# A change to a kernel

A Trainium2 kernel in Tile. Each change is traced through the code before it is run; then its result is given, and at the end why.

## The inputs

From the reference program:

~~~python
kernel_name = 'mk_adaln_attn_ffn_d2_seqx_r4_9a46e1'
~~~

The reference program's inputs, by name, type and shape:

~~~text
x: float32 [8, 512, 256]
cond_512: float32 [8, 128]
itok_BxS_0_999: int32 [8, 512]
itok_BxS_0_4: int32 [8, 512]
cond_64: float32 [8, 64]
fside_Bx32_0: float32 [8, 32]
mask_BxS_ik0: int32 [8, 512]
L0_cond_k_aff_w: float32 [256, 128]
L0_cond_k_aff_b: float32 [256]
L0_cond_k_w: float32 [256, 256]
L0_cond_k_b: float32 [256]
L0_cond_o_aff_w: float32 [256, 128]
L0_cond_o_aff_b: float32 [256]
L0_cond_o_w: float32 [256, 256]
L0_cond_o_b: float32 [256]
L0_attn_w_qkv: float32 [768, 256]
L0_attn_b_qkv: float32 [768]
L0_attn_w1_write: float32 [64, 256]
L0_attn_w2_write: float32 [64, 256]
L0_attn_w1_read: float32 [64, 256]
L0_attn_w2_read: float32 [64, 256]
L0_attn_w_out: float32 [256, 256]
L0_attn_b_out: float32 [256]
L0_attn_decay_logits: float32 [16]
L0_attn_bias_scale: float32 [16]
L0_cond2_pw_g: float32 [250, 256]
L0_cond2_pw_b: float32 [250, 256]
L0_cond2_cp_g: float32 [5, 256]
L0_cond2_cp_b: float32 [5, 256]
L0_cond2_tm_g: float32 [5, 256]
L0_cond2_tm_b: float32 [5, 256]
L0_cond2_ms_g: float32 [3, 256]
L0_cond2_ms_b: float32 [3, 256]
L0_cond2_mem_W1: float32 [128, 256]
L0_cond2_mem_b1: float32 [256]
L0_cond2_mem_W2: float32 [256, 256]
L0_cond2_mem_b2: float32 [256]
L0_cond2_mem_g: float32 [256]
L0_cond2_mem_be: float32 [256]
L0_cond2_noi_W1: float32 [64, 256]
L0_cond2_noi_b1: float32 [256]
L0_cond2_noi_W2: float32 [256, 256]
L0_cond2_noi_b2: float32 [256]
L0_cond2_noi_g: float32 [256]
L0_cond2_noi_be: float32 [256]
L0_cond2_res_W1: float32 [32, 256]
L0_cond2_res_b1: float32 [256]
L0_cond2_res_W2: float32 [256, 256]
L0_cond2_res_b2: float32 [256]
L0_cond2_res_g: float32 [256]
L0_cond2_res_be: float32 [256]
L0_cond2_int_W1: float32 [1536, 256]
L0_cond2_int_b1: float32 [256]
L0_cond2_int_W2: float32 [256, 256]
L0_cond2_int_b2: float32 [256]
L0_cond2_int_g: float32 [256]
L0_cond2_int_be: float32 [256]
L0_cond2_aw: float32 [6]
L0_ffn_Wr: float32 [256, 8]
L0_ffn_br: float32 [8]
L0_ffn_W1: float32 [8, 256, 1024]
L0_ffn_b1: float32 [8, 1024]
L0_ffn_W2: float32 [8, 1024, 256]
L0_ffn_b2: float32 [8, 256]
L1_cond_down_project: float32 [256, 64]
L1_cond_down_gamma: float32 [128, 64]
L1_cond_down_beta: float32 [128, 64]
L1_cond_up_project: float32 [64, 256]
L1_cond_up_gamma: float32 [128, 256]
L1_cond_up_beta: float32 [128, 256]
L1_attn_Wq: float32 [256, 256]
L1_attn_bq: float32 [256]
L1_attn_Wk: float32 [256, 256]
L1_attn_bk: float32 [256]
L1_attn_Wv: float32 [256, 256]
L1_attn_bv: float32 [256]
L1_attn_Wo: float32 [256, 256]
L1_attn_bo: float32 [256]
L1_attn_orf: float32 [64, 16]
L1_cond2_W_dec: float32 [128, 7710]
L1_cond2_b_dec: float32 [7710]
L1_cond2_V: float32 [30, 256]
L1_ffn_weight_q: int8 [256, 256]
L1_ffn_weight_scale: float32 [256]
L1_ffn_bias: float32 [256]
~~~

## The kernel

This version passes the check below. Parts that the changes do not touch are left out, as marked.

~~~python
import itertools
from contextlib import ExitStack
import numpy as np
import concourse.bass as bass
import concourse.tile as tile
from concourse import mybir
from concourse._compat import with_exitstack
from concourse.masks import make_identity
F32 = mybir.dt.float32
BF16 = mybir.dt.bfloat16
I32 = mybir.dt.int32
I8 = mybir.dt.int8
# ... lines 13 to 15 left out
P = 128
NB = 8
S = 512
NT = 4
D = 256
H = 16
# ... lines 22 to 33 left out
def tile_kernel(ctx: ExitStack, tc: tile.TileContext, t, out):
# ... lines 35 to 37 left out
    def pool(ctx, name, bufs=1, side="left", space=None):
        kw = {} if space is None else dict(space=space)
        return ctx.enter_context(tc.tile_pool(name=name, bufs=bufs, side=side, reuse_waits="tile", **kw))
    PSUM = bass.MemoryType.PSUM
    pinned = [None]
    def pin(ins):
        if pinned[0] is not None:
            tc.add_manual_dep(ins.ins, pinned[0].ins.name,
                              mybir.DependencyInfo(mybir.DependencyClass.NoSync,
                                                   mybir.DependencyReason.DATA),
                              reason="order of products")
# ... lines 49 to 61 left out
    def load(pool, name, shape, view=None, dt=F32):
        w = pool.tile(shape, dt, tag="w_" + name, name="w_" + name)
        nc.sync.dma_start(out=w, in_=t[name] if view is None else view)
# ... lines 65 to 84 left out
    def stage_a1(ctx):
        cp = pool(ctx, "a1c")
        wk = pool(ctx, "a1w", 2)
        xp = pool(ctx, "a1x", 1, "right")
        ps_mm = pool(ctx, "a1mm", 2, space=PSUM)
        ps_qk = pool(ctx, "a1qk", 4, space=PSUM)
# ... lines 91 to 98 left out
        kaff = load(xp, "ck_affT", [P, D])
        kaffb = load(xp, "ck_affb", [P, 2])
        kwT = load(xp, "ck_wT", [P, 2, D], rows(t["ck_wT"], 2))
        kb = load(xp, "ck_b", [P, 2])
        xT0 = load_xT(0)
        oaff = load(xp, "co_affT", [P, D])
        oaffb = load(xp, "co_affb", [P, 2])
        owT = load(xp, "co_wT", [P, 2, D], rows(t["co_wT"], 2))
        ob = load(xp, "co_b", [P, 2])
        dlp = load(xp, "dlp", [P, 4])
        bsp = load(xp, "bsp", [P, 4])
# ... lines 110 to 112 left out
        def style(nm, aff, affb, wT):
            st = xp.tile([P, 2, NB], F32, tag="st_" + nm, name="st_" + nm)
# ... lines 115 to 119 left out
            yield st
# ... lines 121 to 126 left out
            for oc in range(2):
                for c in range(2):
                    nc.tensor.matmul(ps[:, oc * NB:(oc + 1) * NB], w2[:, c, oc * P:(oc + 1) * P], st2[:, c],
# ... lines 130 to 132 left out
            yield dm
# ... lines 134 to 144 left out
        NU, NSL = 2, 8
# ... lines 146 to 149 left out
        rawv = raw.rearrange("p h (g t) -> p g h t", t=4)
        e5 = xp.tile([P, 2], F32, tag="e5", name="e5")
        nc.vector.tensor_reduce(e5[:, 0:1], eq[:, 0:4], AX.X, ALU.add)
        nc.vector.tensor_reduce(e5[:, 1:2], eq[:, 8:8 + NSL], AX.X, ALU.add)
        othL = xp.tile([P, 32, 4], BF16, tag="othL", name="othL")
        othR = xp.tile([P, P, 4], BF16, tag="othR", name="othR")
        nc.vector.tensor_scalar(othL, eq[:, 0:4].unsqueeze(1).to_broadcast([P, 32, 4]), e5[:, 0:1], 1e30,
                                ALU.subtract, ALU.mult)
        nc.vector.tensor_copy(othR, eq[:, 0:4].unsqueeze(1).to_broadcast([P, P, 4]))
        othLf = othL.rearrange("p n t -> p (n t)")
        othRf = othR.rearrange("p n t -> p (n t)")
        both = xp.tile([P, 16, 4], BF16, tag="both", name="both")
        nc.vector.tensor_scalar(both, othL[:, 0:16], e5[:, 1:2], None, ALU.add)
        bothf = both.rearrange("p n t -> p (n t)")
        pick = xp.tile([P, NSL, 64], BF16, tag="pick", name="pick")
        nc.vector.tensor_tensor(pick, othRf.rearrange("p (s q) -> p s q", q=64),
                                eq[:, 8:8 + NSL].unsqueeze(2).to_broadcast([P, NSL, 64]), ALU.add)
        nmk = xp.tile([P, NT, 32], BF16, tag="nmk", name="nmk")
        nc.vector.memset(nmk, 0.0)
        nc.vector.memset(nmk[:, :, 0:4], 1.0)
        identb = cp.tile([P, P], BF16, tag="identb", name="identb")
        nc.vector.tensor_copy(identb, ident)
        g16 = [slice(32 * j, 32 * j + 16) for j in range(NT)]
        g32 = [slice(32 * j, 32 * j + 32) for j in range(NT)]
        h64 = [slice(64 * a, 64 * a + 64) for a in range(2)]
        ys = []
        for i in range(2):
            y = xp.tile([P, 2, 1 + S], F32, tag=f"y{i}", name=f"y{i}")
            nc.vector.memset(y[:, :, 0:1], 0.0)
            ys.append(y)
# ... lines 180 to 186 stand in the diff
                self.wm = scaled(b, "wm", kwT, st_k) if b else wm0
            def keys(self, oc):
                b = self.b
                if oc == 0:
                    self.kxF = xp.tile([P, 2, S], F32, tag="big", bufs=2, name=f"kxF{b}")
                ps = mm("kx_ps")
                for c in range(2):
                    pmm(ps, self.wm[:, c, oc * P:(oc + 1) * P], self.xT[:, c], start=c == 0, stop=c == 1)
                nc.scalar.activation(self.kxF[:, oc], ps, AF.Identity, bias=kb[:, oc:oc + 1], scale=dmk[:, oc, b:b + 1])
                if oc == 1:
                    kxd = dr.tile([D, S], F32, tag="kxd", name=f"kxd{b}")
                    ond = self.ond = dr.tile([D, S], F32, tag="ond", name=f"ond{b}")
                    nc.sync.dma_start(out=rows(kxd, 2), in_=self.kxF)
                    self.kxv = kxd.rearrange("(h d) s -> d h s", d=DH)
                    self.onv = ond.rearrange("(h d) s -> d h s", d=DH)
            def raws(self, u):
                for j in range(NT):
                    lo = j * P + u * 64
                    nc.sync.dma_start(out=raw[g16[j]], in_=self.kxv[:, :, lo:lo + 64])
            def spread(self, u):
                T = self.T[u] = xp.tile([P, 2 * NSL, 64], F32, tag="T", bufs=2, name="T")
                Tb = self.Tb[u] = xp.tile([P, 2 * NSL, 64], BF16, tag="Tb", bufs=1, name="Tb")
                nc.scalar.copy(T.rearrange("p g (h t) -> p g h t", t=4), rawv)
                nc.gpsimd.tensor_copy(Tb, T)
            def turned(self, u):
                T = self.T[u]
                Vt = self.Vt[u] = xp.tile([P, NSL, P], F32, tag="Vt", bufs=2, name="Vt")
                for half in range(2):
                    ps = mm("Vt_ps")
# ... lines 216 to 239 stand in the diff
                MT = xp.tile([P, P], BF16, tag="MT", bufs=2, name="MT")
                nc.scalar.copy(MT, pst)
                C = self.C[u] = []
                for a in range(2):
# ... lines 244 to 256 stand in the diff
                if a == 0:
                    self.on = xp.tile([P, H * 64], F32, tag="on", bufs=1, name="on").rearrange("p (h n) -> p h n", h=H)
                on, Vt, E = self.on, self.Vt[u], self.E
                ps = mm("ko_ps")
                for sl in range(NSL):
                    for j in range(NT):
                        pmm(ps[g32[j], sl * 64:(sl + 1) * 64], Vt[h64[a], sl, g32[j]],
                            E[j][h64[a], sl * 64:(sl + 1) * 64], start=sl == 0, stop=sl == NSL - 1)
                z = xp.tile([P, S], F32, tag="z", bufs=1, name="z")
                nc.vector.transpose(z, ps)
                zv = z.rearrange("p (n x) -> p n x", x=32)
                rz = xp.tile([P, 16], F32, tag="rz", bufs=2, name="rz")
                nc.vector.reciprocal(rz, zv[:, :, 16])
                nc.vector.tensor_tensor(zv[:, :, 0:DH], zv[:, :, 0:DH],
                                        rz.unsqueeze(2).to_broadcast([P, 16, DH]), ALU.mult)
                z2 = xp.tile([P, S], F32, tag="z2", bufs=1, name="z2")
                nc.vector.transpose(z2, z)
                nc.gpsimd.tensor_copy(on.rearrange("p h (s a t) -> p s a h t", a=2, t=4)[:, :, a],
                                      z2.rearrange("p (s h t) -> p s h t", s=NSL, t=4))
                if a == 1:
                    for j in range(NT):
                        lo = j * P + u * 64
                        nc.sync.dma_start(out=self.onv[:, :, lo:lo + 64], in_=on[g16[j]])
            def back(self):
                b = self.b
                self.oT = xp.tile([P, 2, S], F32, tag="big", bufs=2, name=f"oT{b}")
                nc.sync.dma_start(out=self.oT, in_=rows(self.ond, 2))
                self.wo = scaled(b, "wo", owT, st_o)
            def result(self, oc):
                b = self.b
                ps = mm("y_ps")
                for c in range(2):
# ... lines 289 to 295 stand in the diff
                conds[b] = Cond(b)
            return conds[b]
        c0, c1 = cond(0), cond(1)
        c0.load()
        c0.keys(0)
        c0.keys(1)
        c0.raws(0)
        c1.load()
        c1.keys(0)
        c1.keys(1)
        wB = load(xp, "wvl", [P, 2, 512], rows(t["wvl"], 2))
        bv = bc(cp, "bv", D)
        wqp = load(xp, "wqp", [P, 2, 512], rows(t["wqp"], 2))
        wkp = load(xp, "wkp", [P, 2, 512], rows(t["wkp"], 2))
        bqp = load(xp, "bqp", [P, 4])
        bkp = load(xp, "bkp", [P, 4])
        bout = bc(cp, "bout", D)
        wout = load(cp, "wout", [P, 2, D], rows(t["wout"], 2))
        for i, nm in enumerate(("pid", "cid", "mid")):
            nc.sync.dma_start(out=ids[:, i], in_=t[nm])
        nc.vector.tensor_scalar(ids[:, 1], ids[:, 1], NMS, None, ALU.mult)
        nc.vector.tensor_tensor(ids[:, 1], ids[:, 1], ids[:, 2], ALU.add)
        nc.vector.tensor_scalar(bqp, bqp, DH ** -0.5, None, ALU.mult)
        def ln_sigmoid(name, l, n):
            o = cp.tile([P, n], F32, tag=name, name=name)
            sp = wk.tile([P, H], F32, tag="sp", name="sp")[:, :n]
            nc.scalar.activation(sp, l, AF.Abs)
            nc.scalar.activation(sp, sp, AF.Exp, scale=-1.0)
            nc.scalar.activation(sp, sp, AF.Ln, bias=1.0)
# ... lines 325 to 345 left out
        ramps = xp.tile([P, NT * 2 * H, 6], F32, tag="L", name="ramps", bufs=1).rearrange("p n e -> p (n e)")
# ... lines 347 to 355 left out
        def decays():
# ... lines 357 to 364 left out
            yield
            for h in range(H):
                nc.scalar.activation(wt[:, h], dif, AF.Exp, scale=lnd[:, h:h + 1])
                if h == 7:
                    yield
            nc.gpsimd.affine_select(wt, wt, pattern=[[0, H], [1, P]], compare_op=ALU.is_gt,
                                    fill=0.0, base=0, channel_multiplier=-1)
            yield
        lines = []
        for i in range(2):
            sl = xp.tile([P, NT, 4, 32], F32, tag=f"ln{i}", name=f"ln{i}")
            nc.gpsimd.memset(sl, 0.0)
            lines.append(sl)
        vones = []
        for i in range(2):
# ... lines 380 to 382 left out
            vones.append(v1)
        above = cp.tile([P, NT * P], BF16, tag="above", name="above")
# ... lines 385 to 391 left out
        for i in range(2):
            nm = cp.tile([P, NT, 4, 32], BF16, tag=f"nm{i}", name=f"nm{i}")
            nc.gpsimd.memset(nm, 0.0)
            nmaxs.append(nm)
        maxs = []
        for i in range(2):
            mx = cp.tile([P, 4, 16], F32, tag=f"mx{i}", name=f"mx{i}")
            nc.gpsimd.memset(mx, -3e38)
            maxs.append(mx)
        def points(b):
            y = ys[b % 2]
            v1 = vones[b % 2]
            pts = xp.tile([P, 2, NT * 2 * H, 4], F32, tag="big", bufs=2, name="pts")
            for j in range(NT):
                lo = 1 + j * P
                psb = mm("vl_ps")
                for c in range(2):
                    pmm(psb[:, :448], y[:, c, lo:lo + P], wB[:, c, :448], start=c == 0, stop=c == 1)
                for c in range(2):
                    pmm(psb[:, 448:], y[:, c, lo - 1:lo - 1 + P], wB[:, c, 448:], start=c == 0, stop=c == 1)
                nc.vector.tensor_tensor(v1[:, j, :, 0:DH],
                                        psb[:, :D].rearrange("p (h d) -> p h d", d=DH),
                                        bv.rearrange("p (h d) -> p h d", d=DH), ALU.add)
                nc.scalar.copy(pts[:, :, j * 2 * H:(j + 1) * 2 * H],
                               psb[:, D:].rearrange("p (a h d) -> p a h d", a=2, d=4))
                if j < NT - 1:
                    yield
            p2, p1 = pts[:, 0], pts[:, 1]
            NL = NT * 2 * H
            L = xp.tile([P, NL, 6], F32, tag="L", name="L", bufs=1)
            M = xp.tile([P, H * 64], F32, tag="on", name="M", bufs=1)[:, :NL * 6].rearrange("p (n e) -> p n e", e=6)
            def products(eng, o, u, v, part):
                if part == 0:
                    eng.tensor_tensor(o[:, :, 0:3], u[:, :, 0:1].to_broadcast([P, NL, 3]), v[:, :, 1:4], ALU.mult)
# ... lines 426 to 437 stand in the diff
            nrm = xp.tile([P, NL], F32, tag="nrm", name="nrm", bufs=1)
            nc.vector.tensor_reduce(nrm, M, AX.X, ALU.add)
            yield
            nc.scalar.activation(nrm, nrm, AF.Sqrt)
            nc.vector.tensor_scalar(nrm, nrm, 1e-12, None, ALU.max)
            nc.vector.reciprocal(nrm, nrm)
            units[b] = L.rearrange("p (t h) e -> p t h e", t=NT), nrm.rearrange("p (t h) -> p t h", t=NT)
            yield
        def tables(b, g):
            y = ys[b % 2]
            L, nrm = units[b]
            new = lambda nm, n=S: wk.tile([P, n], F32, tag=nm, name=nm, bufs=3)
            qt0, qts, ktc, kts, kt1 = tabs[b, g] = \
                new("qt0"), new("qts"), new("ktc"), new("kts"), new("kt1", P)
            gs = slice(g * P, (g + 1) * P)
            for w, q in ((wqp, True), (wkp, False)):
                sl = lines[0 if q else 1]
                hs = slice((0 if q else H) + g * 4, (0 if q else H) + g * 4 + 4)
                for j in range(NT):
                    l6 = L[:, j, hs]
                    nc.gpsimd.tensor_tensor(sl[:, j, :, 16:22], l6 if q else rev6(l6),
                                            nrm[:, j, hs].unsqueeze(2).to_broadcast([P, 4, 6]), ALU.mult)
                ps = mm("qt_ps" if q else "kt_ps")
                for c in range(2):
                    pmm(ps, w[:, c, gs], y[:, c, 1:1 + S], start=c == 0, stop=False)
                for j in range(NT):
                    pmm(ps[:, j * P:(j + 1) * P], sl[:, j].rearrange("p h e -> p (h e)"), ident,
                        start=False, stop=j == NT - 1)
                if q:
                    nc.scalar.activation(qt0, ps, AF.Identity, bias=bqp[:, g:g + 1], scale=sq[:, g:g + 1])
                    for dst, src, n in ((0, 1, 2), (3, 3, 1)):
                        nc.gpsimd.tensor_tensor(
                            qts[:, dst * P:(dst + n) * P].rearrange("p (j q) -> p j q", q=P),
                            qt0[:, src * P:(src + n) * P].rearrange("p (j q) -> p j q", q=P),
                            fq[:, g].unsqueeze(1).to_broadcast([P, n, P]), ALU.mult)
                    nc.scalar.activation(qts[:, 2 * P:3 * P], qts[:, 3 * P:], AF.Copy, scale=far[:, g:g + 1])
                else:
                    nc.vector.scalar_tensor_tensor(
                        kts.rearrange("p (j k) -> p j k", k=P), ps.rearrange("p (j k) -> p j k", k=P),
                        bkp[:, g:g + 1], fk[:, g].unsqueeze(1).to_broadcast([P, NT, P]), ALU.add, ALU.mult)
                    nc.scalar.activation(ktc, ps, AF.Copy, scale=isline)
                    nc.scalar.activation(kt1, kts[:, 0:P], AF.Copy, scale=far[:, g:g + 1])
                yield
        class RowShift:
            def __init__(self, hg, tabs):
# ... lines 483 to 487 left out
                self.mx = maxs[hg % 2]
                self.nm = nmaxs[hg % 2]
            def first(self, gs):
                q, k, mx = self.q, self.k, self.mx
                r16 = {g: slice(32 * g, 32 * g + 16) for g in gs}
                tl = lambda j: slice(j * P, (j + 1) * P)
                bank = lambda nm: {g: ps_qk.tile([P, S], F32, tag="qk", name=nm) for g in gs}
# ... lines 495 to 500 left out
                for g in gs:
                    nc.vector.tensor_reduce(mx[:, g, 0:4], d[g].rearrange("p (j k) -> p j k", k=P), AX.X, ALU.max)
# ... lines 503 to 505 left out
                for g in gs:
                    nc.vector.tensor_reduce(mx[:, g, 7:8], o[g][:, :3 * P], AX.X, ALU.max)
            def second(self, gs):
                q, k, mx = self.q, self.k, self.mx
                r16 = {g: slice(32 * g, 32 * g + 16) for g in gs}
                tl = lambda j: slice(j * P, (j + 1) * P)
                o = {g: ps_qk.tile([P, S], F32, tag="qk", name="mx_m") for g in gs}
                for g in gs:
                    pmm(o[g][:, 0:P], q[r16[g], tl(1)], k[r16[g], 0:P], start=True, stop=False)
                for g in gs:
                    pmm(o[g][:, P:3 * P], q[r16[g], tl(2)], k[r16[g], 0:2 * P], start=False, stop=True)
                for g in gs:
                    nc.vector.tensor_reduce(mx[:, g, 5:14:4],
                                            o[g][:, :3 * P].rearrange("p (j k) -> p j k", k=P), AX.X, ALU.max)
            def done(self):
                nm, mx = self.nm, self.mx
                nc.vector.tensor_tensor(mx[:, :, 6], mx[:, :, 9], mx[:, :, 13], ALU.max)
                nc.vector.tensor_tensor(mx[:, :, 0:4], mx[:, :, 0:4], mx[:, :, 4:8], ALU.max)
                nc.vector.tensor_scalar(nm[:, :, :, 0], mx[:, :, 0:4].rearrange("p g j -> p j g"), -1.0, None,
                                        ALU.mult)
                ps = ps_mm.tile([P, S], BF16, tag="mm", name="nm_t")
                for j in range(NT):
                    ptr(ps[:, j * P:(j + 1) * P], nm[:, j].rearrange("p g e -> p (g e)"), identb)
                mt = wk.tile([P, S], BF16, tag="mt", name="mt")
                nc.scalar.copy(mt, ps)
                return mt
# ... lines 532 to 539 left out
        class Heads:
            def __init__(self, b, hg, tabs, AO, mt):
                self.b, self.hg, self.tabs, self.AO, self.mt = b, hg, tabs, AO, mt
# ... lines 543 to 554 left out
            def scores(self, gs):
                qt0, qts, ktc, kts, kt1 = self.tabs
                kw = dict(skip_group_check=True, start=False)
                return [[((self.d[g], onesb[r32[g]], self.mt[r32[g]]), dict(stop=False, **kw)) for g in gs]] + \
                    [[((self.d[g][:, tl(k)], kts[r16[g], tl(k)], qt0[r16[g], tl(k)]), dict(stop=k == 3, **kw))
                      for g in gs] for k in range(NT)]
            def weights(self, gs):
                for g in gs:
                    e = self.ed[g] = wk.tile([P, NT, P], F32, tag="ed", name="ed", bufs=6)
                    nc.scalar.activation(e.rearrange("p k q -> p (k q)"), self.d.pop(g), AF.Exp)
                    zeroed.append(nc.gpsimd.affine_select(
                        e, e, pattern=[[0, NT], [1, P]], compare_op=ALU.is_ge, fill=0.0, base=0,
                        channel_multiplier=-1))
            def left(self, gs, part):
                qt0, qts, ktc, kts, kt1 = self.tabs
                mt = self.mt
                o = self.o = {g: ps_qk.tile([P, S], F32, tag="qk", name=f"o{part}") for g in gs}
                if part == 0:
                    return [
                        [((o[g][:, 0:3 * P], onesb[r32[g]], mt[r32[g], P:]), dict(start=True, stop=False)) for g in gs],
                        [((o[g][:, 0:P], kts[r32[g], 0:P], qts[r32[g], 0:P]), dict(start=False, stop=False)) for g in gs],
                        [((o[g][:, P:3 * P], kt1[r32[g], :], qts[r32[g], P:3 * P]), dict(start=False, stop=True)) for g in gs]]
                return [
                    [((o[g][:, 0:2 * P], onesb[r32[g]], mt[r32[g], 2 * P:]), dict(start=True, stop=False)) for g in gs],
                    [((o[g][:, 2 * P:3 * P], onesb[r32[g]], mt[r32[g], 3 * P:]), dict(start=False, stop=False)) for g in gs],
                    [((o[g][:, 0:2 * P], kts[r32[g], P:2 * P], qts[r32[g], P:3 * P]), dict(start=False, stop=False)) for g in gs],
                    [((o[g][:, 2 * P:3 * P], kts[r32[g], 2 * P:3 * P], qts[r32[g], 3 * P:]), dict(start=False, stop=True)) for g in gs]]
            def left_weights(self, gs, part):
                for g in gs:
                    e = self.eo[g, part] = wk.tile([P, 3 * P], F32, tag="eo", name="eo", bufs=10)
                    nc.scalar.activation(e, self.o[g][:, :3 * P], AF.Exp)
            def values(self):
                v1 = vones[self.b % 2]
                av = ps_qk.tile([P, S], F32, tag="qk", name="av")
# ... lines 589 to 613 left out
            xr = wk.tile([P, NT, D], F32, tag="xr", name=f"xr{b}", bufs=1)
# ... lines 615 to 618 left out
        def finish(b, AO, xr):
# ... lines 620 to 625 left out
            yield
            for j in range(NT):
# ... lines 628 to 631 left out
                if j == 1:
                    yield
            stored.append(nc.sync.dma_start(out=rows(x1d[b], NT), in_=xr))
            yield
        def states():
# ... lines 637 to 642 left out
            w1 = xp.tile([P, 4, D], F32, tag="Vt", name="mw1", bufs=2)
            vec = [raw.rearrange("p h n -> p (h n)")[:NB].rearrange("p (i f) -> p i f", f=D),
                   xp.tile([P, 4, D], F32, tag="on", bufs=1, name="mvec")[:NB],
                   xp.tile([P, 4, D], F32, tag="T", bufs=2, name="mvec")[:NB]]
# ... lines 647 to 651 left out
            for u, (nm, k, src) in enumerate(zip(names, rows_in, ("sT", "c64T", "fsT"))):
# ... lines 653 to 656 left out
                w2.append(w)
                for i, q in enumerate(("_b2", "_g", "_be")):
                    nc.sync.dma_start(out=vec[u][:, i], in_=t[nm + q].partition_broadcast(NB))
            iwa = xp.tile([P, 4, D], F32, tag="T", bufs=2, name="iwa")
            iwb = xp.tile([P, 4, D], F32, tag="Vt", bufs=2, name="iwb")
            nc.sync.dma_start(out=iwa, in_=rows(t["int_W1"], 12)[:, 4:8])
            nc.sync.dma_start(out=iwb[:, 0:2], in_=rows(t["int_W1"], 12)[:, 8:10])
            for _ in range(6):
                yield
# ... lines 666 to 677 left out
            yield
# ... lines 679 to 687 left out
            yield
# ... lines 689 to 695 left out
            yield
            stat = layernorm_stats(wk, [vec[u][:, 0] for u in range(3)], NB)
            for u in range(3):
                nc.vector.tensor_scalar(vec[u][:, 0], vec[u][:, 0], *stat[u], ALU.subtract, ALU.mult)
                nc.vector.tensor_tensor(vec[u][:, 0], vec[u][:, 0], vec[u][:, 1], ALU.mult)
                nc.vector.tensor_tensor(vec[u][:, 0], vec[u][:, 0], vec[u][:, 2], ALU.add)
            yield
            yield
            ps = mm("mt_ps")
            for q in range(6):
                ptr(ps[:, q * NB:(q + 1) * NB], vec[q // 2][:, 0, (q % 2) * P:(q % 2 + 1) * P], ident[:NB, :NB])
            nc.vector.tensor_copy(vT.rearrange("p q b -> p (q b)"), ps[:, :6 * NB])
            yield
            ps = mm("bi_ps")
            for fc in range(2):
                for q in range(6):
                    w = (iwa[:, q] if q < 4 else iwb[:, q - 4])
                    pmm(ps[:, fc * NB:(fc + 1) * NB], w[:, fc * P:(fc + 1) * P], vT[:, q], start=q == 0, stop=q == 5)
            for fc in range(2):
                nc.vector.tensor_scalar(biasT[:, fc], ps[:, fc * NB:(fc + 1) * NB], ib1[:, fc:fc + 1], None, ALU.add)
            yield
        A, B = (0, 1), (2, 3)
        units, tabs = {}, {}
        steps = [(b, g) for b in range(NB) for g in range(4)]
        def take(gen, n=1):
            for _ in range(n):
                next(gen, None)
        order = [(c0, 0), (c0, 1), (c1, 0), (c1, 1)]
        decay = decays()
        point = points(0)
        def front(k):
            c, u = order[k]
# ... lines 728 to 771 stand in the diff
        point = end = none
        def places(b, g):
# ... lines 774 to 780 stand in the diff
            of_n = lambda name, *a: (lambda: getattr(n, name)(*a))
            of_m = lambda name, *a: (lambda: getattr(m, name)(*a))
            of_y = lambda name, *a: (lambda: getattr(y, name)(*a))
            pt = lambda: take(point)
# ... lines 785 to 827 stand in the diff
            if g == 0:
                AO = wk.tile([P, NT, D], F32, tag="AO", name=f"AO{b}")
                point = points(b + 1) if b + 1 < NB else none
            h = Heads(b, g, tabs.pop((b, g)), AO, mt)
            if g == 3:
                h.xr = residual(b)
            table = tables(*steps[i + 2]) if i + 2 < len(steps) else none
            shift = RowShift((g + 1) % 4, tabs[steps[i + 1]]) if i + 1 < len(steps) else None
            due = places(b, g)
            def place(k):
                for call in due[k]:
                    call()
            together(h.incidence(A), last.left(B, 0) if last else ())
# ... lines 841 to 879 stand in the diff
            last.left_weights(B, part)
        last.values()
        last.gather()
        take(end, 9)
        take(finish(last.b, last.AO, last.xr), 9)
        take(state, 99)
    with ExitStack() as sub:
        stage_a1(sub)
    glob = pool(ctx, "glob2", 1, "right")
    xres = glob.tile([P, NTILE, D], F32, tag="xres", name="xres")
    def load_x(b):
        nc.sync.dma_start(out=xres[:, b * NT:(b + 1) * NT], in_=rows(x1d[b], NT))
    gates = glob.tile([P, 2, NTILE], F32, tag="gates", name="gates")
    yrow = glob.tile([P, 2, NTILE], I32, tag="yrow", name="yrow")
    ysc = [dram.tile([NE * CAP, D], F32, tag=f"ysc{b}", name=f"ysc{b}") for b in range(NB)]
    usc = dram.tile([NB, KF, D + 1], F32, tag="usc", name="usc")
    moe = ctx.enter_context(ExitStack())
    mp2 = pool(moe, "moe2")
    bufT = mp2.tile([P, 2, NE, NB, CAP], F32, tag="bufT", name="bufT")
    lg = mp2.tile([P, NTILE, NE], F32, tag="lg", name="lg")
    top = mp2.tile([P, 2, NTILE], F32, tag="top", name="top")
    keep = mp2.tile([P, 2, NTILE], F32, tag="keep", name="keep")
    def stage_a2(ctx):
        gp = pool(ctx, "a2g", 4, "right")
        up = pool(ctx, "a2u", 2, "right")
        cp = pool(ctx, "a2c")
        wk = pool(ctx, "a2w", 2)
        ps_t = pool(ctx, "a2t", 3, space=PSUM)
        ps_h = pool(ctx, "a2h", 1, space=PSUM)
        ps_o = pool(ctx, "a2o", 2, space=PSUM)
        ps_d = pool(ctx, "a2d", 2, space=PSUM)
        NU = NTILE // 2
        U2 = range(2)
        got = {}
        def gather(u):
            got[u] = [[gp.tile([P, w, D], F32, tag=f"g{k}", name=f"g{k}_{n}") for k, w in enumerate((2, 6))]
                      for n in (2 * u, 2 * u + 1)]
            for k, nm in enumerate(("tab_pw", "tab_cm")):
                for i in U2:
                    n = 2 * u + i
                    yield nc.gpsimd.indirect_dma_start(
# ... lines 921 to 923 left out
        for ins, after in zip(itertools.chain(gather(0), gather(1)), zeroed[-9:-1]):
            tc.add_manual_dep(ins.ins, after.ins.name,
                              mybir.DependencyInfo(mybir.DependencyClass.NoSync, mybir.DependencyReason.DATA),
                              reason="order of gathers")
# ... lines 928 to 933 left out
        iw2 = load(cp, "int_W2", [P, 2, D], rows(t["int_W2"], 2))
# ... lines 935 to 937 left out
        wr = load(cp, "Wr", [P, 2, NE], rows(t["Wr"], 2))
# ... lines 939 to 958 left out
        slot = cp.tile([P, NS], F32, tag="slot", name="slot")
        nc.gpsimd.iota(slot, pattern=[[1, NS]], base=1, channel_multiplier=0,
                       allow_small_or_imprecise_dtypes=True)
# ... lines 962 to 971 left out
        cats, hids, xcs, xh_, hh_, ss_, tt_, xct_, sels, hots = ({} for _ in range(10))
        def turn(u, i):
# ... lines 974 to 976 left out
            js = slice(i * P, (i + 1) * P)
            for h, pair in enumerate(((xres[:, n], ss_.pop(n)), (hh_.pop(n), tt_.pop(n)))):
# ... lines 979 to 981 left out
                nc.scalar.copy(cats[u][:, 4 * h:4 * h + 4, js], ps)
# ... lines 983 to 1014 left out
        def choose(b):
            G = [P, NT, NE]
# ... lines 1017 to 1032 left out
            M = new("M", G)
            nc.vector.tensor_tensor(M, oh[:, 0], oh[:, 1], ALU.add)
            sels[b] = oh, e, M
        def places(b):
            oh, e, M = sels[b]
# ... lines 1038 to 1040 left out
            pmm(pf, tri, M.rearrange("p j e -> p (j e)"), start=True, stop=False)
            for j in range(NT - 1):
                n = NT - 1 - j
                pmm(pf[:, (j + 1) * NE:].rearrange("p (j e) -> p j e", e=NE), ones,
                    M[:, j].unsqueeze(1).to_broadcast([P, n, NE]), start=False, stop=j == NT - 2)
# ... lines 1046 to 1059 left out
        def one_hot(b, js):
            sd = sels[b]
            for j in js:
# ... lines 1063 to 1113 left out
        for it in range(1, NU + 7):
            ok = lambda d: it - d if 0 <= it - d < NU else None
            u, v, w, y, z = (ok(d) for d in range(5))
            if u is not None and u < LEAD:
                u = None
            ahead = gather(it + 1) if LEAD <= it + 1 < NU else None
            if u is None and ahead:
                for _ in ahead:
                    pass
            mv = up.tile([P, 4, 2], F32, tag="mv", name="mv", bufs=4)
            if u is not None:
                bn(mv, [xres[:, 2 * u + i] for i in U2], 0)
            if v is not None:
                turn(v, 0)
            if y is not None:
# ... lines 1129 to 1133 left out
            lo, hi = (0 if u is not None else 2), (4 if y is not None else 2)
            if lo < hi:
                rs = inverse(mv, lo, hi)
            if u is not None:
                normalize((u,), rs, negated_means(mv, rs, 2), ahead)
            if w is not None:
                layer1(w, 0)
            if y is not None:
# ... lines 1142 to 1145 left out
            if u is not None:
                mv2, rs2 = pathway((u,))
            if z is not None:
                logits_turn(z)
            if v is not None:
# ... lines 1151 to 1156 left out
            if w is not None:
                layer1(w, 1)
                silu(w)
            if u is not None:
                compartment((u,), mv2, rs2)
            if z is not None:
# ... lines 1163 to 1171 left out
        G = [P, NTILE, NE]
# ... lines 1173 to 1186 left out
    def fetch(b, i):
# ... lines 1188 to 1190 left out
        yq[n, k] = cr.tile([P, D], F32, tag=f"yg{i}", name=f"yg{i}_{b}", bufs=2 if i < 4 else 1)
# ... lines 1192 to 1198 left out
    def load_c():
        dgb = load(cr, "dgb", [P, 128])
        ugb = load(cr, "ugb", [P, 512])
        dp = load(cr, "dp", [P, 2, 64], rows(t["dp"], 2))
        up = load(cr, "up", [64, D])
        wq = load(cr, "WqT", [P, 2, D], rows(t["WqT"], 2))
        wk_ = load(cr, "WkT", [P, 2, D], rows(t["WkT"], 2))
        wv = load(cr, "WvT", [P, 2, D], rows(t["WvT"], 2))
        wo = load(cr, "WoT", [P, 2, D], rows(t["WoT"], 2))
        bq = load(cr, "bq", [P, 2])
        bk = load(cr, "bk", [P, 2])
# ... lines 1210 to 1217 left out
    def stage_b(ctx):
# ... lines 1219 to 1233 left out
        b1 = load(wp, "b1", [P, NE, 8])
# ... lines 1235 to 1283 left out
    def stage_c(ctx):
# ... lines 1285 to 1295 left out
        V = load(cp, "V", [KF, D])
        wq8 = load(cp, "wq8", [P, 2, D // 4], rows(t["wq8"], 2), dt=I32).bitcast(I8)
# ... lines 1298 to 1317 left out
        for i in range(2):
            kv = cp.tile([P, 2, 2, 4, 32], F32, tag=f"kv{i}", name=f"kv{i}")
            nc.gpsimd.memset(kv, 0.0)
            kvs.append(kv)
            vts.append(cp.tile([P, NT, D], F32, tag=f"cv{i}", name=f"cv{i}"))
# ... lines 1323 to 1330 left out
        def combine(b, js=range(NT)):
            for n in (b * NT + j for j in js):
# ... lines 1333 to 1335 left out
        class Front:
# ... lines 1337 to 1371 left out
            def project(self, nm):
                w, bias = (wq, bq) if nm == "q" else (wk_, bk)
                u = wk.tile([P, 2, S], F32, tag=nm + "T", name=nm + "T")
# ... lines 1375 to 1386 left out
            def values(self, js):
                v1 = vts[self.b % 2]
                for j in js:
# ... lines 1390 to 1393 left out
            def kfeatures(self, c):
# ... lines 1395 to 1398 left out
                for j in range(NT):
                    js = slice(j * P, (j + 1) * P)
                    for r in range(4):
                        pmm(ps[r][:, js], kT[R4[r], c, js], bdf[R4[r]], start=j == 0, stop=False)
                    for r in range(4):
                        pmm(ps[r][:, js], kT2[R4[r], c, js], bnf[R4[r]], start=False, stop=j == 3)
# ... lines 1405 to 1436 left out
            def keyvalues_turned(self):
# ... lines 1438 to 1441 left out
                pt = ps.rearrange("p (u e) -> p u e", e=32)
                kvf = kv.rearrange("p u c r e -> p (u c r) e")
                nc.vector.tensor_copy(kvf[0:64, :, 0:16], pt[0:64, :, 0:16])
                nc.scalar.copy(kvf[64:128, :, 16:32], pt[64:128, :, 16:32])
# ... lines 1446 to 1451 left out
                at = self.at = wk.tile([P, 2, S], F32, tag="at", name="at")
# ... lines 1453 to 1467 left out
            def out(self, js):
                for j in js:
                    n = self.b * NT + j
                    ps = small("wo_ps")
                    for c in range(2):
                        pmm(ps[:, :D], self.at[:, c, j * P:(j + 1) * P], wo[:, c], start=c == 0, stop=c == 1)
                    nc.vector.tensor_tensor(xres[:, n], xres[:, n], ps[:, :D], ALU.add)
# ... lines 1475 to 1587 left out
def pack(i):
    f = lambda a: np.ascontiguousarray(a)
    col = lambda a: f(a.reshape(-1, P).T)
# ... lines 1591 to 1593 left out
    d["x"], d["xT"] = f(x), f(x.T)
    d["sT"] = f(i["cond_512"].T)
    p = "L0_cond_"
    d["ck_affT"], d["ck_affb"] = f(i[p + "k_aff_w"].T), col(i[p + "k_aff_b"])
    d["ck_wT"], d["ck_b"] = f(i[p + "k_w"].T), col(i[p + "k_b"])
    d["co_affT"], d["co_affb"] = f(i[p + "o_aff_w"].T), col(i[p + "o_aff_b"])
    d["co_wT"], d["co_b"] = f(i[p + "o_w"].T), col(i[p + "o_b"])
# ... lines 1601 to 1606 left out
    d["wqp"], d["wkp"] = slots(w[:D].T), slots(w[D:2 * D].T)
# ... lines 1608 to 1611 left out
    d["wvl"] = f(np.concatenate([w[2 * D:], i[p + "w2_read"], i[p + "w2_write"],
                                 i[p + "w1_read"], i[p + "w1_write"]], 0).T)
    d["bv"] = f(b[2 * D:])
    d["wout"], d["bout"] = f(i[p + "w_out"].T), i[p + "b_out"]
    d["dl"] = i[p + "decay_logits"]
    ids = lambda a: f(a.reshape(-1, P).T)
    d["pid"], d["cid"], d["mid"] = ids(i["itok_BxS_0_999"]), ids(i["itok_BxS_0_4"]), ids(i["mask_BxS_ik0"])
    d["c64T"], d["fsT"] = f(i["cond_64"].T), f(i["fside_Bx32_0"].T)
# ... lines 1620 to 1640 left out
    for q in "qkvo":
        d[f"W{q}T"] = f(i[p + "W" + q].T)
    d["bq"], d["bk"] = col(i[p + "bq"]), col(i[p + "bk"])
    d["bv1"], d["bo"] = i[p + "bv"], i[p + "bo"]
    d["orfT"] = f(i[p + "orf"].T)
    p = "L1_cond2_"
    d["W_dec"] = f(i[p + "W_dec"].reshape(P, D + 1, KF).transpose(0, 2, 1))
    d["b_dec"] = f(i[p + "b_dec"].reshape(D + 1, KF).T)
    d["V"] = i[p + "V"]
    p = "L1_ffn_"
    d["wq8"] = f(i[p + "weight_q"].T).view(np.int32)
# ... lines 1652 to 1667 left out
~~~

## The check

Each version is built for the chip and then run in the instruction-level simulator with its race detector on. The run must end, and the outputs must be finite and agree with the reference within bounds. A version can fail by a data race, a semaphore race, a deadlock, NaN or inf, wrong values, a read of memory that it has not written, or a refusal by the build. The simulator fills memory that was never written with NaN and refuses most reads of bytes that still belong to an earlier tile. Tile gives a tile its slot at its first write; tiles of one tag take their slots in the order in which the code first writes them, while other ready work may be reordered; a deadlock over slots is found when the kernel is built.

## Change 1, to the kernel above

~~~diff
--- before.py
+++ after.py
@@ -180,7 +180,7 @@
         class Cond:
             def __init__(self, b):
                 self.b = b
-                self.T, self.Tb, self.Vt, self.mx, self.C, self.E = {}, {}, {}, {}, {}, {}
+                self.T, self.Tb, self.Vt, self.C, self.E = {}, {}, {}, {}, {}
             def load(self):
                 b = self.b
                 self.xT = load_xT(b) if b else xT0
@@ -216,24 +216,21 @@
                     for i in range(4):
                         ptr(ps[:, i * P:(i + 1) * P], T[:, (half * 4 + i) * 2:(half * 4 + i) * 2 + 2].rearrange("p g r -> p (g r)"), ident)
                     nc.scalar.copy(Vt[:, half * 4:half * 4 + 4].rearrange("p s e -> p (s e)"), ps)
-            def gram(self, ps, M, js):
+            def gram(self, ps, M):
                 for sl in range(NSL):
                     for a in range(2):
-                        for j in js:
+                        for j in range(NT):
                             m = M[g16[j], 2 * sl + a]
                             pmm(ps[j][h64[a], sl * 64:(sl + 1) * 64], m, m, start=False, stop=sl == NSL - 1)
-            def largest(self, u, js):
-                if js[0] == 0:
-                    self.mx[u] = xp.tile([P, NT, NSL], F32, tag="kmx", bufs=2, name="kmx")
-                mx = self.mx[u]
-                ps = {j: ps_qk.tile([P, S], F32, tag="qk", name="ks_b") for j in js}
-                for j in js:
+            def largest(self, u):
+                mx = xp.tile([P, NT, NSL], F32, tag="kmx", bufs=2, name="kmx")
+                ps = [ps_qk.tile([P, S], F32, tag="qk", name="ks_b") for j in range(NT)]
+                for j in range(NT):
                     pmm(ps[j], othLf[g32[j]], othRf[g32[j]], start=True, stop=False)
-                self.gram(ps, self.Tb[u], js)
-                for j in js:
+                self.gram(ps, self.Tb[u])
+                for j in range(NT):
                     nc.vector.tensor_reduce(mx[:, j], ps[j].rearrange("p (s q) -> p s q", q=64), AX.X, ALU.max)
-                if js[0] == 2:
-                    nc.vector.tensor_scalar(nmk[:, :, 8:8 + NSL], mx, -1.0, None, ALU.mult)
+                nc.vector.tensor_scalar(nmk[:, :, 8:8 + NSL], mx, -1.0, None, ALU.mult)
             def shift(self, u):
                 pst = ps_mm.tile([P, S], BF16, tag="mm", name="nmk_t")[:, :P]
                 ptr(pst, nmk.rearrange("p j e -> p (j e)"), identb)
@@ -244,13 +241,13 @@
                     c = xp.tile([P, NSL, 64], BF16, tag=f"C{a}", bufs=1, name=f"C{a}")
                     nc.gpsimd.tensor_tensor(c, pick, MT[:, h64[a]].unsqueeze(1).to_broadcast([P, NSL, 64]), ALU.mult)
                     C.append(c.rearrange("p s q -> p (s q)"))
-            def weights(self, u, js):
-                ps = {j: ps_qk.tile([P, S], F32, tag="qk", name="ks_f") for j in js}
+            def weights(self, u):
+                ps = [ps_qk.tile([P, S], F32, tag="qk", name="ks_f") for j in range(NT)]
                 for a in range(2):
-                    for j in js:
+                    for j in range(NT):
                         pmm(ps[j][h64[a]], bothf[g32[j]], self.C[u][a][g32[j]], start=True, stop=False)
-                self.gram(ps, self.T[u], js)
-                for j in js:
+                self.gram(ps, self.T[u])
+                for j in range(NT):
                     self.E[j] = xp.tile([P, S], F32, tag="kE", bufs=4, name="kE")
                     self.latest = nc.scalar.activation(self.E[j], ps[j], AF.Exp, scale=DH ** -0.5)
             def out(self, u, a):
@@ -289,7 +286,6 @@
                     pmm(ps, self.wo[:, c, oc * P:(oc + 1) * P], self.oT[:, c], start=c == 0, stop=c == 1)
                 nc.vector.tensor_scalar(ys[b % 2][:, oc, 1:1 + S], ps, dmo[:, oc, b:b + 1],
                                         ob[:, oc:oc + 1], ALU.mult, ALU.add)
-        L, R = (0, 1), (2, 3)
         conds = {}
         def cond(b):
             if b not in conds:
@@ -426,12 +422,10 @@
                 else:
                     eng.tensor_tensor(o[:, :, 3:5], u[:, :, 1:2].to_broadcast([P, NL, 2]), v[:, :, 2:4], ALU.mult)
                     eng.tensor_tensor(o[:, :, 5:6], u[:, :, 2:3], v[:, :, 3:4], ALU.mult)
-            for part in range(2):
-                products(nc.gpsimd, L, p1, p2, part)
-            products(nc.vector, M, p2, p1, 0)
-            yield
-            products(nc.vector, M, p2, p1, 1)
-            yield
+            for o, u, v in ((L, p1, p2), (M, p2, p1)):
+                for part in range(2):
+                    products(nc.gpsimd, o, u, v, part)
+                yield
             nc.vector.tensor_tensor(L, L, M, ALU.subtract)
             nc.gpsimd.tensor_tensor(M, L, L, ALU.mult)
             yield
@@ -728,44 +722,42 @@
             c.spread(u)
             if k + 1 < len(order):
                 order[k + 1][0].raws(order[k + 1][1])
-            c.largest(u, L)
-            c.largest(u, R)
+            c.largest(u)
             c.turned(u)
         front(0)
         c0.shift(0)
-        for k in range(4):
+        for k in range(3):
             c, u = order[k]
-            if k + 1 < 4:
-                front(k + 1)
-            c.weights(u, L)
-            if k == 3:
-                take(point)
-            c.weights(u, R)
+            front(k + 1)
+            c.weights(u)
             with tc.issue_after(c.latest.ins):
                 take(decay)
-            if k + 1 < 4:
-                order[k + 1][0].shift(order[k + 1][1])
-            if k == 3:
-                take(point)
+            order[k + 1][0].shift(order[k + 1][1])
             c.out(u, 0)
-            if k == 3:
-                take(point)
             c.out(u, 1)
             if k == 1:
                 c0.back()
-            if k == 2:
-                c0.result(0)
-                c0.result(1)
-        take(point, 99)
+        c1.weights(1)
+        for oc in range(2):
+            c0.result(oc)
+        take(point, 4)
+        c1.out(1, 0)
+        take(point)
+        c1.out(1, 1)
+        take(point)
         cond(2).load()
         cond(2).keys(0)
-        for st_ in steps[:2]:
-            take(tables(*st_), 99)
+        cond(2).keys(1)
+        cond(2).raws(0)
+        take(point, 99)
+        take(tables(*steps[0]), 99)
         state = states()
         shift = RowShift(0, tabs[steps[0]])
+        table = tables(*steps[1])
         for gs in (A, B):
             shift.first(gs)
             shift.second(gs)
+            take(table)
         mt = shift.done()
         none = iter(())
         last = done = None
@@ -774,7 +766,7 @@
             n = cond(b + 2) if b + 2 < NB else None
             m = cond(b + 3) if b + 3 < NB else None
             y = cond(b + 1) if b + 1 < NB else None
-            out = [[] for _ in range(6)]
+            out = [[] for _ in range(9)]
             def put(k, of, *calls):
                 if of is not None:
                     out[k].extend(calls)
@@ -785,43 +777,42 @@
             fin = lambda: take(end)
             st = lambda: take(state)
             if g == 0:
-                put(0, n, of_n("keys", 1), of_n("raws", 0))
                 put(0, y, of_y("back"))
-                put(2, y, of_y("result", 0))
-                put(3, y, of_y("result", 1))
-                put(4, y, pt)
+                put(3, y, of_y("result", 0))
+                put(4, y, of_y("result", 1))
                 put(5, y, pt)
-                put(5, n, of_n("spread", 0), of_n("raws", 1))
+                put(6, n, of_n("spread", 0), of_n("raws", 1))
+                put(8, y, pt)
             elif g == 1:
-                put(0, y, pt)
-                out[0].append(fin)
-                put(1, y, pt)
-                put(2, n, of_n("largest", 0, L), of_n("turned", 0))
                 put(2, y, pt)
-                put(3, n, of_n("largest", 0, R))
                 put(3, y, pt)
                 out[4].append(fin)
                 put(4, y, pt)
-                put(5, n, of_n("shift", 0), of_n("spread", 1))
                 out[5].append(fin)
                 put(5, y, pt)
+                put(6, n, of_n("spread", 1))
+                put(6, y, pt)
+                put(7, n, of_n("largest", 0))
+                out[8].append(fin)
+                put(8, y, pt)
             elif g == 2:
-                put(0, n, of_n("weights", 0, L))
-                put(1, n, of_n("weights", 0, R))
-                put(2, n, of_n("out", 0, 0))
-                put(3, n, of_n("out", 0, 1), of_n("largest", 1, L))
-                put(4, n, of_n("largest", 1, R))
-                put(5, n, of_n("turned", 1))
+                put(0, n, of_n("shift", 0))
+                put(1, n, of_n("weights", 0))
+                put(2, n, of_n("turned", 0))
+                put(4, n, of_n("out", 0, 0))
+                put(5, n, of_n("out", 0, 1))
+                put(6, m, of_m("load"))
+                put(7, n, of_n("largest", 1))
+                put(8, m, of_m("keys", 0))
             else:
                 put(0, n, of_n("shift", 1))
-                put(1, n, of_n("weights", 1, L))
-                put(2, n, of_n("weights", 1, R))
-                put(3, n, of_n("out", 1, 0))
-                put(4, n, of_n("out", 1, 1))
-                put(4, m, of_m("load"))
-                put(5, m, of_m("keys", 0))
+                put(1, n, of_n("weights", 1))
+                put(2, n, of_n("turned", 1))
+                put(4, n, of_n("out", 1, 0))
+                put(5, n, of_n("out", 1, 1))
+                put(8, m, of_m("keys", 1), of_m("raws", 0))
             if n is None:
-                for k in range(6):
+                for k in (2, 3, 4, 5, 8):
                     out[k].append(st)
             return out
         for i, (b, g) in enumerate(steps):
@@ -841,39 +832,40 @@
             h.decay(A)
             if last:
                 last.left_weights(B, 0)
-            take(table)
+            place(0)
+            take(table, 2)
+            place(1)
+            place(2)
             if shift:
                 shift.first(A)
-            place(0)
             together(h.scores(A), last.left(B, 1) if last else ())
             if last:
                 last.left_weights(B, 1)
             h.weights(A)
             if shift:
                 shift.second(A)
-            place(1)
+            place(3)
             if last:
                 last.values()
             if shift:
                 shift.first(B)
-            place(2)
+            place(4)
+            if shift:
+                shift.second(B)
             together(h.incidence(B), h.left(A, 0))
             h.decay(B)
             h.left_weights(A, 0)
-            if shift:
-                shift.second(B)
-            take(table)
+            place(5)
+            mt = shift.done() if shift else None
             together(h.scores(B), h.left(A, 1))
             h.left_weights(A, 1)
             h.weights(B)
-            mt = shift.done() if shift else None
-            place(3)
             if last:
                 last.gather()
                 if last.hg == 3:
                     end = finish(last.b, last.AO, last.xr)
-            place(4)
-            place(5)
+            for k in range(6, 9):
+                place(k)
             last = h
         for part in range(2):
             together(last.left(B, part))
~~~

### Trace

1. The hunks in order.
 - `Cond.__init__`: drops `self.mx`.
 - `gram`, `largest`: work on all four `j` at once, so each takes four `qk` tiles instead of two; `kmx` keeps bufs=2.
 - `weights`: likewise four `qk` tiles, four `kE` tiles.
 - `L, R` at stage level are removed.
 - `points`: both `M` products move to gpsimd, after a `yield` that follows the `L` products.
 - Prologue: three trips instead of four, `c1` tail written out, `take(point, 4)` before `c1.out(1, 0)`, `keys(1)` and `raws(0)` of condition 2 moved here, first tables split.
 - `places`: nine lists instead of six; `spread(1)` before `largest(0)`; `st` only in lists 2, 3, 4, 5, 8.
 - Main loop: `take(table, 2)` early, places 0 to 2 before `shift.first(A)`, `shift.done()` earlier.

2. Names. Does anything still read the removed `L`, `R`? The printed callers now pass no `js`; inside `points`, `L` is its own tile. `mx` in `largest` is local and is read there by the `nmk` write. This closes.

3. Engines. `products(nc.gpsimd, o, u, v, part)` reads `p1`, `p2` and writes `L`, `M`, all from `xp`, which is SBUF. The Trainium skill (PSUM) bars GpSimd only from PSUM. Legal.

4. `decays`. It is taken three times instead of four. The printed yields are: one before the loop, one at `h == 7`, one after `affine_select`. The third take reaches the last one, so `wt` is complete on the printed lines.

5. `nmk` and `C`. Prologue: `front(0)`, `shift(0)`, then `front(1)`, `weights(0)`, `shift(1)`. Steady state: `largest(0)` at (g1, 7), `shift(0)` at (g2, 0), `weights(0)` at (g2, 1), `largest(1)` at (g2, 7), `shift(1)` at (g3, 0). Each `nmk` is turned before the next one is written, and each `C` is used before its replacement.

6. `Tb` has bufs=1. `spread(1)` at (g1, 6) writes a new `Tb` before `largest(0)` at (g1, 7) reads the old one. Is that a cycle? The copy waits for the products of `largest(0)`. Those need the old `Tb` and `qk` slots; place 6's own `point` take at g1 is the sixth and issues no product. Nothing on that path needs the new `Tb`. Late, but not circular.

7. Prologue use of tag `on` (bufs=1). `c1.out(1, 0)` first writes `on`; the following `take(point)` is the fifth and first writes `M`; then `c1.out(1, 1)` finishes `on` and stores it. The `M` products wait for that store. The gpsimd copy in `out(1, 1)` depends on nothing in `M` and may be placed ahead as ready work. No cycle, given that reordering.

8. `qk` slots around `weights`. At (g2, 1), four `ks_f` tiles are needed while `h.d` of pair A is still alive, as `scores(A)` comes later. If `d` sat in `ps_qk` (bufs=4), two free slots could not serve. The lines that allocate `d` (543 to 554) and lines 91 to 98, where further PSUM pools may stand, are left out. The printed pools take six of eight banks, so a two-slot pool for `d` is possible. This stays undecided and is not used.

9. Tables. `take(table, 2)` now also writes the new `kts` (bufs=3) before `last.left(B, 1)` has read the oldest. `kt_ps` is then held until those products are done. One of two `mm` slots is blocked; intermediate `mm` tiles can use the other one once `qt_ps` is evacuated into `qt0`, whose oldest copy was last read by `scores(B)` one step before on the printed lines. No cycle in ordinary trips.

10. `points(b+1)` count. Takes: g0 has two (places 5, 8), g1 has six (2, 3, 4, 5, 6, 8). Take 4 does `j = 3` and the `L` products, take 5 the `M` products, take 6 the subtraction, take 7 the reduction, take 8 sets `units[b+1]`. `tables(b+1, 0)` runs at (b, 2), after them in code. The data exist by name; slots remain to be examined where `states` runs.

11. `states` at b = 6. `n = cond(b + 2) if b + 2 < NB else None` gives None, so `st` starts at (6, 0). Its first take creates `xp.tile([P, 4, D], F32, tag="on", bufs=1, name="mvec")` as `vec[1]` and fills it by DMA. When is that tile last read? Printed yields give: takes 1 to 6 end in `for _ in range(6): yield`; takes 7, 8, 9 end after the three left-out blocks; take 10 does `layernorm_stats` and the scaling; take 11 ends at the second of the two adjacent yields; take 12 does `ptr(..., vec[q // 2][:, 0, ...])`, where q = 2, 3 read `vec[1]`. Any further yield in unseen lines would only make this later.

12. Takes available. Before the change: six per step, so take 12 falls at (6, 1), place 5, ahead of everything in (6, 2). After it: `for k in (2, 3, 4, 5, 8)` gives five per step. (6, 0) supplies 1 to 5 and (6, 1) supplies 6 to 10. In (6, 2), place 2 is take 11 and place 3 is take 12.

13. Who needs `on` meanwhile? `points(7)` runs because `b + 1 < NB`. Its `M`, tag `on`, bufs=1, is first written at take 5, which is (6, 1) place 4, after the first write of `mvec` at (6, 0) place 2. So `M` of `points(7)` cannot get its slot until the transposes of take 12 at (6, 2) place 3 are done.

14. Does work before those transposes need `M`? At i = 26, (6, 2), `tables(*steps[28])` is `tables(7, 0)`, taken by `take(table, 2)` between places 0 and 1. It reads `L, nrm = units[7]`. `nrm` is reduced from `M`, and `L` comes from `L - M`. The gpsimd products into `sl` read both, and `pmm(ps[:, j * P:(j + 1) * P], sl[:, j]...)` reads `sl`. Those products precede the `mt_ps` transposes in the code, and `pin` adds an "order of products" edge from one product to the previous.

15. Could reordering let the transposes pass? The body of `ptr` is left out, so test it without the pin. `mm("qt_ps")` and `mm("kt_ps")` are first written before `mm("mt_ps")`. Taking `mm` as the two-slot `a1mm` pool, `qt_ps` and `kt_ps` each need `sl`, hence `M`, before they can be finished and evacuated. Both slots stay occupied, and `mt_ps`, later in the same tag, gets none. Even unpinned, the transposes cannot go first.

16. The cycle: `M` of `points(7)` waits for the release of `mvec`; `mvec` waits for its transposes; these wait for the products of `tables(7, 0)` by pin or by `mm` slot; those wait for `sl`, `nrm` and `M`. Step 9's finding for ordinary trips does not cover this one.

17. Weighing. The `d` question of step 8, if it bites, would also be a slot deadlock. The cycle of step 16 rests on printed counts (12 takes needed, 10 supplied) and holds on every schedule. It is a cycle over tile slots, which the build should find before any value is computed. The forecast is a deadlock.

Verdict before the run: it deadlocks (chance of passing: 6 in 100).

### Result

The version deadlocked.

~~~text
DeadlockException: Deadlock detected!
Tile M_12024 (needed by I-12105, InstTensorTensor from kernel.py::421) is waiting for a slot of tag 'on' of pool 'a1x' (bufs=1); all of that tag's slots are held by mvec_11646.
Tile xr7_13533 (needed by I-13534, InstDMACopy from kernel.py::609) is waiting for a slot of tag 'xr' of pool 'a1w' (bufs=1); all of that tag's slots are held by xr6_12526.
If the tiles on a line above must be live at the same time, raise bufs= for their tag or give some of them another tag.
  line 1657, in kernel: build(nc, arrays, out)
  line 1649, in build: with tile.TileContext(nc) as tc:
~~~

## Trying a fix

Steps 11 to 16 found it: `mvec_11646` holds the only slot of tag `on`, and `M_12024` is the `M` of `points(7)`. Twelve `st` takes are needed before `tables(7, 0)`, ten come. The line `xr7_13533`, behind `xr6_12526`, is likely the same stall downstream. A sixth take per step closes it.

~~~diff
--- before.py
+++ after.py
@@ -813,5 +813,5 @@
                 put(8, m, of_m("keys", 1), of_m("raws", 0))
             if n is None:
-                for k in (2, 3, 4, 5, 8):
+                for k in (2, 3, 4, 5, 6, 8):
                     out[k].append(st)
             return out
~~~

Six takes in (6, 0) and six in (6, 1) bring take 12, the last reader of `mvec`, to (6, 1) place 8, ahead of `take(table, 2)` in (6, 2). Products between the first write of `M` and that take need tables of condition 6 only, so `M` may wait without a cycle. The risk is an `mm` or `qk` slot in the left-out blocks of `states`, or a second fault in steps 26 to 31 hidden so far; both look small. Chance of passing: 84 in 100.

The patched version passed the check.

The pass confirms that the sixth take per step removes the cycle, and with it the stall at `xr`. It was not run on a chip. The patch cures the fault and keeps every hunk of the change; it gives up only the five-take spacing. `M` of `points(7)` still queues behind `mvec`. By the printed counts, list 0, 1 or 7 would also put take 12 in (6, 1), which no run tested.

## Why change 1 failed

The deciding rule comes from the code and the message: tag "on" of pool `a1x` has bufs=1, and its tiles take the slot in code order, so the last read of one must not depend on the next. In the starting kernel `M` also came behind `mvec`, but six takes per step put take 12 at (6, 1) place 5, ahead of `tables(7, 0)`.

On a chip. The build stops while the instructions are being ordered, so no program exists and nothing reaches a chip.

The trace in hindsight. Steps 10 to 16 decided it, and their counts recompute.

Step 6 is false in "is the sixth": with two takes at g0, the take at g1 place 6 is the seventh, the reduction.

Steps 8, 9 and 15 leaned on left-out lines for `d`, `mm` and `ptr`. The patched version keeps `weights` at (g2, 1), `spread(1)` at (g1, 6) and `take(point, 4)` in the prologue, and it passes. So the `qk` doubt of step 8, the late `Tb` of step 6 and the `on` order of step 7 did not block.

To carry over. When a change alters how many times per step a generator is advanced, recount at which step its tile in a shared tag is last read, and check that nothing which that read must wait for, by data, by a pinned order or by the slots of another tag, needs the tile that waits for its slot. Here this bites in the last conditions, where `states` runs.
